# A change to a kernel

A Trainium2 kernel in Tile. Each change is traced through the code before it is run; then its result is given, and at the end why.

## The inputs

The reference program's inputs, by name, type and shape:

~~~text
x: float32 [12500, 256]
src: int32 [200000]
dst: int32 [200000]
L0_gnn_W_pre: float32 [256, 256]
L0_gnn_b_pre: float32 [256]
L0_gnn_W1: float32 [256, 256]
L0_gnn_b1: float32 [256]
L0_gnn_W2: float32 [256, 256]
L0_gnn_b2: float32 [256]
L0_gnn_W_post: float32 [256, 256]
L0_gnn_b_post: float32 [256]
L1_gnn_weight: float32 [256, 256]
L1_gnn_attn_l: float32 [4, 64]
L1_gnn_attn_r: float32 [4, 64]
~~~

## The kernel

This version passes the check below. Parts that the changes do not touch are left out, as marked.

~~~python
from contextlib import ExitStack
import concourse.bass as bass
import concourse.tile as tile
from concourse import mybir
from concourse._compat import with_exitstack
from concourse.masks import make_identity
F32 = mybir.dt.float32
BF16 = mybir.dt.bfloat16
I32 = mybir.dt.int32
AF = mybir.ActivationFunctionType
ALU = mybir.AluOpType
AX = mybir.AxisListType
PSUM = bass.MemoryType.PSUM
DRAM = bass.MemoryType.DRAM
P = 128
# ... lines 16 to 36 left out
):
    nc = tc.nc
    N, D = x.shape
# ... lines 40 to 43 left out
    WN = WT * P
    NW = -(-N // WN)
    NT = NW * WT
    ET = -(-E // P)
    EG = -(-ET // P)
    U = -(-E // (NW * P)) + 2
    assert EG * P >= ET + U and N <= E and D == H * C
# ... lines 51 to 54 left out
    dram = ctx.enter_context(tc.tile_pool(name="dram", bufs=1, space=DRAM))
# ... lines 56 to 80 left out
    with tc.tile_pool(name="prep", bufs=1) as prep:
        full = E // (P * P)
        whole, rest = divmod(E - full * P * P, P)
# ... lines 84 to 154 left out
    with tc.tile_pool(name="deg", bufs=1) as deg:
# ... lines 156 to 169 left out
        for t0 in range(0, ET, B):
# ... lines 171 to 173 left out
            for v, hot, m in ((place, hot_p, P), (tile_of, hot_t, NT)):
                nc.vector.tensor_tensor(hot[:, :n, :],
# ... lines 176 to 183 left out
    def load_x(w, name):
        t = work.tile([P, WT, D], F32, name=name, bufs=3)
        n0, n1 = w * WN, min((w + 1) * WN, N)
# ... lines 187 to 229 left out
    def add_edges(table):
        with tc.tile_pool(name="edges", bufs=2) as ep:
            for w in range(NW):
# ... lines 233 to 235 left out
                end = nc.values_load(bounds[0:1, 1, w:w + 1], min_val=0, max_val=ET,
                                     skip_runtime_bounds_check_because=why)
                with tc.For_i(first, end, U) as t:
                    to = ep.tile([P, U], F32, name="to")
# ... lines 240 to 244 left out
                    for j in range(U):
                        got = ep.tile([P, D], F32, name="got", bufs=16)
                        nc.gpsimd.indirect_dma_start(
                            out=got, out_offset=None, in_=table[:],
                            in_offset=bass.IndirectOffsetOnAxis(ap=frm[:, j:j + 1], axis=0))
                        hot = ep.tile([P, WN], F32, name="hot", bufs=4)
                        nc.vector.tensor_scalar(hot, iota_n, to[:, j:j + 1], None,
                                                op0=ALU.is_equal)
                        for c in range(WT):
                            nc.tensor.matmul(acc[c], hot[:, c * P:(c + 1) * P], got,
# ... lines 255 to 311 left out
    with tc.tile_pool(name="att", bufs=2) as ap:
        for t0 in range(0, NT, G):
# ... lines 314 to 316 left out
            for j in range(g):
                nc.gpsimd.indirect_dma_start(
                    out=xa[:, j, :], out_offset=None, in_=table3[:],
                    in_offset=bass.IndirectOffsetOnAxis(ap=dst_i[:, t0 + j:t0 + j + 1], axis=0))
                nc.gpsimd.indirect_dma_start(
                    out=al[:, j, :], out_offset=None, in_=left,
                    in_offset=bass.IndirectOffsetOnAxis(ap=al_i[:, t0 + j:t0 + j + 1], axis=0))
# ... lines 324 to 346 left out
            n0, n1 = t0 * P, min((t0 + g) * P, N)
# ... lines 348 to 372 left out
):
    nc = tc.nc
    N, D = x.shape
# ... lines 376 to 379 left out
    CE = J * P
    NCH = -(-E // CE)
    NT = -(-N // P)
# ... lines 383 to 391 left out
    DR = D + H
# ... lines 393 to 399 left out
    dram = ctx.enter_context(tc.tile_pool(name="fdram", bufs=1, space=DRAM))
# ... lines 401 to 404 left out
    AC = -(-N // CE)
# ... lines 406 to 413 left out
    KL = 16
# ... lines 415 to 420 left out
    listed = dram.tile([P, KL, 6], F32, name="listed")
    starts = dram.tile([1, NT + KL], I32, name="starts")
    late_hot = dram.tile([P, KL * P], F32, name="late_hot")
    late_end = dram.tile([KL * P, DR], F32, name="late_end")
# ... lines 425 to 456 left out
    ring = ctx.enter_context(ExitStack())
# ... lines 458 to 510 left out
    with tc.tile_pool(name="fprep", bufs=1) as prep:
        LB = 16
        R = 2 * LB
        NL = 2 * LAG + P
        L = 7
# ... lines 516 to 519 left out
        I = J * max(Q)
        BLOCK = 4 * max(CP)
# ... lines 522 to 528 left out
        last = E - (NCH - 1) * CE
        edges = ExitStack()
        rows_p = edges.enter_context(tc.tile_pool(name="frows", bufs=1))
        def load_edges(e, pad, name):
            t = rows_p.tile([NCH, CE], I32, name=name)
            if last < CE:
                nc.vector.memset(t[:, last:], pad)
# ... lines 536 to 539 left out
            nc.sync.dma_start(t[NCH - 1:NCH, :last], e[None, (NCH - 1) * CE:])
# ... lines 541 to 566 left out
        def fetch(n):
            nonlocal fetched
            for k in range(fetched, min(fetched + n, KR)):
                c, j = divmod(k, J)
                nc.gpsimd.indirect_dma_start(
                    out=raw[c][:, j, :D], out_offset=None, in_=x[:],
                    in_offset=bass.IndirectOffsetOnAxis(ap=raw_i[:, k:k + 1], axis=0))
# ... lines 574 to 578 left out
        def load_x():
            g = len(xs)
            n0, n1 = g * G * P, min((g + 1) * G * P, N)
# ... lines 582 to 625 left out
        BQ = P // LB
# ... lines 627 to 702 left out
        with tc.tile_pool(name="fpsum", bufs=2, space=PSUM) as psum, \
# ... lines 704 to 751 left out
            def count_block(k, j0):
                m = min(JB[k], J - j0)
                n, q_n, rows = CP[k], Q[k], J * Q[k]
                hot = prep.tile([P, R * BLOCK], BF16, name="hot_r", bufs=2)
                hot = hot[:, :R * m * n].rearrange("p (r j c) -> p r j c", j=m, c=n)
                near = near_t[:, None, j0:j0 + m, c_of[k]:c_of[k + 1]]
                nc.vector.tensor_tensor(
                    hot, near.to_broadcast([P, R, m, n]),
# ... lines 760 to 762 left out
                for j in range(m):
                    for q in range(q_n):
                        i = (j0 + j) * q_n + q
                        nc.tensor.matmul(parts[k], slide[:, I - 1 - i:I - 1 - i + rows],
                                         hot[:, :, j, q * L:(q + 1) * L], start=(i == 0),
                                         stop=(i == rows - 1))
            def place(k):
# ... lines 770 to 772 left out
                hot = new_hot_n()
                hot = hot[:rows, :L * aw].rearrange("i (l a) -> i l a", a=aw)
                nc.vector.tensor_tensor(hot, a_bf[:rows, k, :, None].to_broadcast([rows, L, aw]),
                                        iota_a[:rows, :, :aw], ALU.is_equal)
                a0, a1 = a_of[k], min(a_of[k] + aw, NA)
                for i in range(a0 // 512, -(-a1 // 512)):
                    b0, b1 = max(a0, i * 512), min(a1, (i + 1) * 512)
                    for l in range(L):
                        nc.tensor.matmul(count[i][:, b0 - i * 512:b1 - i * 512], tiles[:, :, l],
                                         hot[:, l, b0 - a0:b1 - a0], start=False, stop=False,
# ... lines 783 to 788 left out
                for r0, a0 in ((0, w0 * BQ), (R, w0 * BQ - 1)):
                    a, end = max(a0, 0), a0 + nw * BQ
                    while a < end:
                        i, o = divmod(a, 512)
                        m = min(end - a, 512 - o)
# ... lines 794 to 824 left out
            def scale(both):
                nonlocal done
                make_scales()
                g = to_scale.pop(0)
# ... lines 829 to 856 left out
            for s, (k, j0) in enumerate(blocks):
# ... lines 858 to 862 left out
                if due and due[0][0] <= s:
                    norms(due.pop(0)[1])
                    make_scales()
                if late is not None:
# ... lines 867 to 886 left out
            while n_stats < NG or due:
# ... lines 888 to 891 left out
                if due:
                    norms(due.pop(0)[1])
# ... lines 894 to 934 left out
    def check_chunks(work, psum):
        last = E - (NCH - 1) * CE
        far = work.tile([P, 2, NCH], F32, name="far2", bufs=1)
        nc.vector.tensor_reduce(far[:, 0, :], to_t, AX.X, ALU.min)
        c, (n, r) = NCH - 1, divmod(last, P)
# ... lines 940 to 989 left out
    def convolve(ep, table, stride, width, ahead, with_sum, psum, prepare, finish, lacking=False,
# ... lines 991 to 999 left out
        def do(d):
            if d in due:
                due.remove(d)
                if d["fills"]:
                    if taken.get(d["fills"]) is not None:
# ... lines 1005 to 1007 left out
        def run(now=None):
            while due:
                d = min(due, key=lambda d: (d["t"], d["n"]))
                if now is not None and d["t"] > now:
# ... lines 1012 to 1014 left out
        def feed(t):
            if behind and t >= free_at[0] and behind[0][0]():
                _, space, parts = behind.pop(0)
# ... lines 1018 to 1064 left out
        hot_type = F32 if parts is None else BF16
# ... lines 1066 to 1090 left out
        def close(c, acc, t):
# ... lines 1092 to 1095 left out
            def turn(_):
                new_turned(v)
                turn_sums(sb, 0, v)
                if complete[c + 1] > state["w"] and state["next"][1] is not None:
# ... lines 1100 to 1112 left out
            def shift(now):
# ... lines 1114 to 1120 left out
                if w + 1 < NT:
# ... lines 1122 to 1131 left out
                    if rows is None:
# ... lines 1133 to 1135 left out
                    if with_sum:
                        if rows is None:
# ... lines 1138 to 1170 left out
        for t, (c, j) in enumerate(tiles):
# ... lines 1172 to 1177 left out
            if c >= len(raw):
                rows_of = table if parts is None else parts
                nc.gpsimd.indirect_dma_start(
                    out=got, out_offset=None,
                    in_=rows_of[:(NT - TW) * P, :] if some else rows_of[:],
                    in_offset=bass.IndirectOffsetOnAxis(
# ... lines 1184 to 1188 left out
            many = 1 if parts is None else 3
# ... lines 1190 to 1248 left out
    def list_late(pool, psum, ps):
# ... lines 1250 to 1307 left out
        def which():
            late = v["late"] = pool.tile([P, NT], F32, name="is_late", bufs=1)
            nc.vector.tensor_scalar(late, v["f"][:, :, 3], float(LATE), None, op0=ALU.is_ge)
            nc.vector.scalar_tensor_tensor(late[:, NT - 1:], lane, float(N - (NT - 1) * P),
# ... lines 1312 to 1350 left out
        def last_one():
            last = pool.tile([P, NT], F32, name="is_last", bufs=1)
            nc.vector.scalar_tensor_tensor(last, v["pos"], v["all"][:, 1:2], v["late"],
                                           op0=ALU.is_equal, op1=ALU.mult)
            some = pool.tile([P, 6, NT], F32, name="of_last", bufs=1)
            nc.vector.tensor_tensor(some, v["f"].rearrange("p t f -> p f t"),
                                    last[:, None, :].to_broadcast([P, 6, NT]), ALU.mult)
            v["of_last"] = pool.tile([P, 6], F32, name="last_f", bufs=1)
            nc.vector.tensor_reduce(v["of_last"], some, AX.X, ALU.add)
        def hots(b):
            t = slice(b * G, (b + 1) * G)
            v["hot", b] = hot = pool.tile([P, G, P], BF16, name="list_h", bufs=2)
            nc.vector.tensor_tensor(hot, ps["iota"][:, None, :].to_broadcast([P, G, P]),
# ... lines 1364 to 1370 left out
        def put(b):
            if b == 0:
                v["list"] = bank()
            for j in range(G):
                nc.tensor.matmul(v["list"][:, :KL * 6], v["hot", b][:, j, :],
# ... lines 1376 to 1397 left out
            nc.vector.tensor_copy(v["ends"], v["l"][:, :, 4])
        def spans():
            pt = v["pt"] = bank()
            nc.tensor.matmul(pt[:, :KL], v["ones"][0:1, :], v["ends"][0:1, :], start=True,
                             stop=True)
        def spanned():
            first = pool.tile([P, KL], F32, name="first_l", bufs=1)
            nc.vector.tensor_scalar(first, v["pt"][:, :KL], float((XW - 1) * P), None,
                                    op0=ALU.min)
            nc.vector.tensor_copy(v["at"][:, NT:], first[0:1, :])
            nc.vector.tensor_tensor(v["l"][:, :, 4], v["ends"], first, ALU.subtract)
            ok = pool.tile([P, 4], F32, name="ok_l", bufs=1)
            nc.vector.tensor_reduce(ok[:, 0:1], v["l"][:, :, 4], AX.X, ALU.min)
            nc.vector.tensor_scalar(ok[:, 0:1], ok[:, 0:1], 0.0, None, op0=ALU.is_ge)
            nc.vector.tensor_reduce(ok[:, 1:2], v["l"][:, :, 4], AX.X, ALU.max)
            nc.vector.tensor_scalar(ok[:, 1:2], ok[:, 1:2], float(P - 1), None, op0=ALU.is_le)
            room = pool.tile([P, KL], F32, name="room", bufs=1)
            for k, lim in enumerate(LIMITS):
                if k == 0 or lim != LIMITS[k - 1]:
                    nc.vector.tensor_scalar(room[:, k:], v["l"][:, k:, 0],
                                            float(min(lim * P, N) - 1), None, op0=ALU.is_le)
                    nc.vector.tensor_scalar(v["l"][:, k:, 1], v["l"][:, k:, 0],
                                            float(min(lim * P, N) - 1), None, op0=ALU.min)
            nc.vector.tensor_reduce(ok[:, 2:3], room, AX.X, ALU.min)
            nc.vector.tensor_reduce(ok[:, 3:4], ok[:, :3], AX.X, ALU.min)
            v["ok_l"] = ok[:, 3:4]
            nc.sync.dma_start(listed, v["l"])
            nc.sync.dma_start(starts, v["at"])
        def total():
            pt = v["pt"] = bank()
            nc.tensor.matmul(pt[:1, 0:1], v["ok_l"], v["ones"][:, 0:1], start=True, stop=True)
        def verdict():
            nc.vector.tensor_tensor(kept_n, kept_n, v["pt"][:1, 0:1], ALU.add)
            nc.vector.tensor_scalar(bad_row, kept_n, -1.0, float(NCH + 1 + NT + 1 + P),
                                    op0=ALU.mult, op1=ALU.add)
        parts = [begin, None, split_src, split_dst, turn, turned, fields, which, count, counts,
                 before, places, last_one]
        for b in range(NG):
            parts += [lambda b=b: hots(b), None, lambda b=b: put(b)]
        parts += [take, spread, fill, spans, spanned, total, verdict]
        spread_out = []
        for part in parts:
            spread_out += [part, None]
        return [(lambda: done1["w"] >= 11, len(spread_out), spread_out)]
    done1, banks = {"w": 0}, {}
    def give(iota_p, rest):
        banks["iota"], banks["rest"] = iota_p, rest
    with tc.tile_pool(name="psum1", bufs=1, space=PSUM) as psum, \
            tc.tile_pool(name="edges1", bufs=1) as ep, \
            tc.tile_pool(name="fwork1", bufs=2) as work, \
            tc.tile_pool(name="flate1", bufs=1) as late:
        attn = load_late(late)
        convolve(ep, table1, D1, D + 1, 4, True, psum, lambda w: prepare1(work, w),
                 lambda w, b, s, pre, _: finish1(work, psum, w, b, s, pre), raw=raw,
                 rows_p=late, behind=list_late(late, psum, banks), consts=give)
    ring.close()
    rows_p = ctx.enter_context(tc.tile_pool(name="fgots2", bufs=1))
    ap = ctx.enter_context(tc.tile_pool(name="fatt", bufs=1))
    l_all = ap.tile([P, NT, H], F32, name="l_all")
    al = ap.tile([P, NT, H], F32, name="al_all")
    ends = ap.tile([P, NT, CH], F32, name="ends_all")
    late_l = ap.tile([P, KL, 6], F32, name="late_l")
    late_i = ap.tile([P, 2, KL], I32, name="late_i")
    at_i = ap.tile([1, NT + KL], I32, name="starts_i")
    hi_t = ap.tile([P, NT], F32, name="hi_t")
    node = ap.tile([P, 1], F32, name="node_q")
    head = ap.tile([P, H], F32, name="head_q")
    pick = ap.tile([G * H, G, P], F32, name="pick")
    mixes = ap.tile([P, 2 * G, C], F32, name="mixes")
    done2, seen = {"w": 0, "x": 0}, set()
    def mark(key, w):
        seen.add((key, w))
        while (key, done2[key]) in seen:
            done2[key] += 1
    sets = {}
    def prepare2(work, w):
        n = min(P, N - w * P)
        rb = work.tile([P, P], F32, name="rb", bufs=3)
        nc.sync.dma_start(rb, roots[w:w + 1, :].rearrange("a p -> (a p)").partition_broadcast(P))
        xb = work.tile([P, D], F32, name="fxb", bufs=3)
# ... lines 1478 to 1483 stand in the diff
        def in_bank(name, other, shape, n, bufs):
            if w + 1 < NT:
                return psum.tile([P, 512], F32, name=name, bufs=1)[:, :n]
            t = psum.tile(shape, F32, name=other, bufs=bufs)
            return (t.rearrange("p a b -> p (a b)") if len(shape) > 2 else t)[:, :n]
        def fills(name, bank):
            return bank if w + 1 < NT else name + "_last"
        def d():
            pz = in_bank("fX", "facc", [P, D], D, 2)
            pz = v["pz"] = pz.rearrange("p (k n) -> p k n", k=KC)
            for m in range(KC):
                for k in range(KC):
                    nc.tensor.matmul(pz[:, m, :], wb[:, k, m * P:(m + 1) * P], buf[:, k, :P],
                                     start=(k == 0), stop=(k == KC - 1))
        def e():
            y = work.tile([P, KC, P], F32, name="fy", bufs=1)
            for m in range(KC):
                nc.vector.scalar_tensor_tensor(y[:, m, :], v["root"], b2c[:, m:m + 1],
                                               v["pz"][:, m, :], op0=ALU.mult, op1=ALU.add)
            v["z"] = work.tile([P, KC, P], F32, name="fz", bufs=2)
            nc.scalar.activation(v["z"], y, AF.Relu)
            nc.vector.tensor_add(v["x"], v["x"], bias)
        def f():
            po = v["po"] = in_bank("fX", "facc", [P, D], D, 2)
            for m in range(KC):
                nc.tensor.matmul(po, v["z"][:, m, :], wo[:, m, :], start=(m == 0),
                                 stop=(m == KC - 1))
        def g():
            x2 = v["x2"] = work.tile([P, D], F32, name="fx2", bufs=3)
            nc.vector.scalar_tensor_tensor(x2, v["po"], dinv[:, w:w + 1], v["x"],
                                           op0=ALU.mult, op1=ALU.add)
            nc.sync.dma_start(kept_x[w * P:(w + 1) * P, :], x2)
            st = work.tile([P, 6], F32, name="st2")
            nc.vector.bn_stats(st, x2)
            mv = v["mv"] = work.tile([P, 2], F32, name="mv2")
            nc.vector.bn_aggr(mv, st)
            v["sc"] = work.tile([P, 1], F32, name="sc2")
            nc.scalar.activation(v["sc"], mv[:, 1:2], AF.Sqrt, bias=eps)
            mark("x", w)
        def h():
            nc.vector.reciprocal(v["sc"], v["sc"])
            v["nb"] = work.tile([P, 1], F32, name="nb2")
            nc.vector.scalar_tensor_tensor(v["nb"], v["mv"][:, 0:1], -1.0, v["sc"],
                                           op0=ALU.mult, op1=ALU.mult)
            v["h"] = work.tile([P, D], F32, name="h2")
            nc.scalar.activation(v["h"], v["x2"], AF.Relu, bias=v["nb"], scale=v["sc"])
        def i():
            pt = v["pt2"] = in_bank("fY", "fturn", [P, 2 * KC, P], KC * P, 1)
            for k in range(KC):
                nc.tensor.transpose(pt[:, k * P:(k + 1) * P], v["h"][:, k * P:(k + 1) * P], ident)
        def k():
            v["ht"] = work.tile([P, KC, P], F32, name="ht2")
            nc.scalar.activation(v["ht"].rearrange("p k n -> p (k n)"), v["pt2"], AF.Copy)
        d0 = 0 if w < XW else DR
        def q():
            px = v["px"] = in_bank("fY", "behind", [P, 512], DA - d0, 2)
            for k in range(KC):
                nc.tensor.matmul(px, v["ht"][:, k, :], wg[:, k, d0:],
                                 start=(k == 0), stop=(k == KC - 1))
        def r():
            if w < XW:
                xa = work.tile([P, DR], F32, name="fxa", bufs=1)
                nc.scalar.activation(xa, v["px"][:, :DR], AF.Copy)
                nc.scalar.dma_start(table_r[w * P:(w + 1) * P, :], xa)
            nc.scalar.activation(l_all[:, w, :], v["px"][:, DR - d0:], AF.Copy)
            mark("w", w)
        return [(6, d, fills("fpz", "fX")), (8, e, None), (12, f, fills("fpo", "fX")),
                (14, g, None), (16, h, None), (20, i, fills("fpt", "fY")), (22, k, None),
                (26, q, fills("fpx", "fY")), (28, r, None)]
    def softmax(s, m, share=None):
        n, k = s.shape[1], (share if share is not None else s)
        def scores():
            nc.vector.scalar_tensor_tensor(s, s, SLOPE, s, op0=ALU.mult, op1=ALU.max)
            nc.vector.tensor_reduce(m, s, AX.X, ALU.max)
            nc.vector.tensor_sub(s, s, m[:, :, None].to_broadcast([P, n, H]))
            nc.scalar.activation(s, s, AF.Exp)
        def shares():
            nc.vector.tensor_reduce(m, s, AX.X, ALU.add)
            nc.vector.reciprocal(m, m)
            nc.vector.tensor_mul(k, s, m[:, :, None].to_broadcast([P, n, H]))
        return scores, shares
    def store_out(t0, n, res):
        n0, n1 = t0 * P, min((t0 + n) * P, N)
# ... lines 1567 to 1572 left out
    def attend(psum):
# ... lines 1574 to 1586 left out
        def hot_of(row, col):
            hot = new_hot()
            nc.vector.scalar_tensor_tensor(hot, row, 0.0, banks[col].to_broadcast([P, HE]),
                                           op0=ALU.subtract, op1=ALU.is_equal)
            return hot
# ... lines 1592 to 1598 left out
        def late_hots(b):
# ... lines 1600 to 1610 left out
            def keep():
                o = new_hot()[:, :4 * P]
                nc.scalar.activation(o, v["p"], AF.Copy)
                nc.sync.dma_start(late_hot[:, b * 4 * P:(b + 1) * 4 * P], o)
            return [equal, None, turn, None, keep, None]
        def late_ends(k):
# ... lines 1617 to 1632 left out
            def keep():
                o = v["h"][:, 2 * P:2 * P + DR]
                nc.scalar.activation(o, v["p"][:, :DR], AF.Copy)
                nc.sync.dma_start(late_end[k * P:(k + 1) * P, :], o)
            return [load, None, turn, turned, product, keep]
        def alpha_r(b):
            v = {}
            t = slice(b * G, (b + 1) * G)
            def load():
                v["row"] = row_of(rel_rows, b, "rel_all", 2)
            def equal():
                v["h"] = hot_of(v["row"], "node")
# ... lines 1645 to 1655 left out
        def alpha_l(s, b):
            w0, w1 = STAGES[s]
            nw, v, t = w1 - w0, {}, slice(b * G, (b + 1) * G)
            def load():
                v["row"] = row_of(lo_rows, b, "lo_all", 1)
            def equal():
                v["h"] = hot_of(v["row"], "lane")
# ... lines 1663 to 1689 left out
        def group(b):
# ... lines 1691 to 1715 left out
                return f
            def weigh(j0, j1):
                def f():
                    e = slice(j0 * P, j1 * P)
                    nc.vector.scalar_tensor_tensor(v["w"][:, e], v["rel"][:, e], node,
                                                   v["p"][:, :(j1 - j0) * P], op0=ALU.is_equal,
                                                   op1=ALU.mult)
                return f
            def mix():
                v["p"] = bank()[:, :G * C].rearrange("p (t c) -> p t c", c=C)
                for j in range(G):
                    nc.tensor.matmul(v["p"][:, j, :], v["w"][:, j * P:(j + 1) * P],
                                     ends[:, b * G + j, :C], start=True, stop=True)
            def end():
                if whole:
                    add_mix(b * G, G, v["kept"], v["p"])
                else:
                    o = b * G - LATE
                    nc.scalar.activation(mixes[:, o:o + G, :], v["p"], AF.Copy)
            return [load, None, equal, product, taken, lambda: v["soft"][0](),
                    lambda: v["soft"][1](), turn, turned, over(0, 4), weigh(0, 4), over(4, G),
                    weigh(4, G), mix, end]
        def rest(t0, n):
            v = {}
            def load():
                v["kept"] = load_kept(t0, n)
            def end():
                add_mix(t0, n, v["kept"], mixes[:, t0 - LATE:t0 - LATE + n, :])
            return [load, None, None, end]
        def begin():
            nc.sync.dma_start(late_l, listed)
            nc.sync.dma_start(at_i, starts)
            part = ap.tile([P, NT], I32, name="part_2")
            nc.vector.tensor_scalar(part, src_t[:, :AC, :].rearrange("p c j -> p (c j)"),
                                    P.bit_length() - 1, None, op0=ALU.arith_shift_right)
            nc.vector.tensor_copy(hi_t, part)
            q_i = ap.tile([P, 2], I32, name="q_i")
            nc.vector.tensor_copy(q_i[:, 0:1], lane)
            nc.vector.tensor_scalar(q_i[:, 1:2], q_i[:, 0:1], H - 1, None, op0=ALU.bitwise_and)
            nc.vector.tensor_scalar(q_i[:, 0:1], q_i[:, 0:1], H.bit_length() - 1, None,
                                    op0=ALU.arith_shift_right)
            nc.vector.tensor_copy(node, q_i[:, 0:1])
            of_head = ap.tile([P, 1], F32, name="of_head")
            nc.vector.tensor_copy(of_head, q_i[:, 1:2])
            nc.vector.tensor_scalar(head, iota_w[:, :H], of_head, None, op0=ALU.is_equal)
            nc.vector.tensor_copy(banks["node"], node)
        def picked():
            nc.vector.tensor_copy(late_i, late_l[:, :, 0:2].rearrange("p k i -> p i k"))
            for j in range(G):
                nc.scalar.activation(pick[:, j, :].rearrange("k (n h) -> k n h", h=H),
                                     ident[:G * H, None, j * H:(j + 1) * H]
                                     .to_broadcast([G * H, NB, H]), AF.Copy)
        items.append((when("w", 1), 4, [begin, None, picked, None]))
        for t in range(0, NT, G):
            items.append((when("w", XW), G, [lambda t=t + i: ends_of_tile(t) for i in range(G)]))
        for b in range(NG):
            items.append((when("w", XW), 4, alpha_r(b)))
        for b in range(KL // 4):
            items.append((when("w", XW), 6, late_hots(b)))
        for k in range(KL):
            items.append((when("w", XW), 4, late_ends(k)))
        for s in range(len(STAGES) - 1):
            for b in range(NG):
                items.append((when("w", STAGES[s][1]), 4, alpha_l(s, b)))
        for b in range(NG):
            items.append((when("w", LATE), 8, group(b)))
        for t0, n in ((LATE, G), (LATE + G, 4), (LATE + G + 4, 3)):
            items.append((when("x", t0 + n), 1, rest(t0, n)))
        return items
    def give2(iota_p, rest):
        give(iota_p, rest)
        banks["lane"], banks["node"] = rest[:, 0:1], rest[:, 1:2]
        nc.vector.tensor_copy(banks["lane"], lane)
    assert NT - LATE == 2 * G
    def tail_begins():
        def room(n):
            t = rows_p.tile([P, J, 3 * D], BF16, name="fgot", bufs=3)
            return t.rearrange("p j d -> p (j d)").bitcast(F32)[:, :n]
        sets["end"] = room(KL * DR).rearrange("p (k d) -> p k d", d=DR)
        sets["hot"] = room(KL * P)
# ... lines 1796 to 1807 stand in the diff
                break
            nc.gpsimd.indirect_dma_start(
                out=sets["x"][:, k, :], out_offset=None, in_=kept_x[:min(LIMITS[k] * P, N), :],
                in_offset=bass.IndirectOffsetOnAxis(ap=late_i[:, 1, k:k + 1], axis=0))
            sets["n"] = k + 1
    work = ctx.enter_context(tc.tile_pool(name="fwork2", bufs=2))
    ep = ctx.enter_context(tc.tile_pool(name="edges2", bufs=1))
    with tc.tile_pool(name="psum2", bufs=1, space=PSUM) as psum:
        convolve(ep, table2, D, D, 3, False, psum, lambda w: prepare2(work, w),
                 lambda w, b, s, pre, bias: finish2(work, psum, w, b, pre, bias), True,
                 rows_p=rows_p, behind=attend(psum), at_end=tail_begins, consts=give2,
                 parts=parts2)
        fetch_x(NT)
    with tc.tile_pool(name="apsum", bufs=1, space=PSUM) as psum:
        heads = sets["end"].rearrange("p k (h c) -> p k h c", h=H)
        s = ap.tile([P, KL, H], F32, name="tail_s")
        z = [psum.tile([P, 8, NLW, H], F32, name="tail_z", bufs=KL // 8) for b in range(KL // 8)]
        for k in range(KL):
            nc.tensor.matmul(z[k // 8][:, k % 8, :, :], sets["hot"][:, k * P:(k + 1) * P],
                             l_all[:, LATE:, :], start=True, stop=True)
        for b, p in enumerate(z):
            k = slice(b * 8, (b + 1) * 8)
            nc.vector.tensor_tensor(p, p, sets["mask"][:, k, :, None]
                                    .to_broadcast([P, 8, NLW, H]), ALU.mult)
            nc.vector.tensor_reduce(s[:, k, :], p.rearrange("p k w h -> p k h w"), AX.X, ALU.add)
        nc.vector.tensor_add(s, s, heads[:, :, :, C])
        share = psum.tile([P, KL, H], F32, name="tail_share")
        for f in softmax(s, ap.tile([P, KL], F32, name="tail_m"), share):
            f()
        k0 = 0
        for n in [2, 2] + [4] * ((KL - 4) // 4):
            k = slice(k0, k0 + n)
            near = psum.tile([P, 2, 512], F32, name="tail_near", bufs=2)
            near = near.rearrange("p a b -> p (a b)")[:, :n * D]
            near = near.rearrange("p (k h c) -> p k h c", h=H, c=C)
            nc.vector.tensor_mul(near, heads[:, k, :, :C],
                                 share[:, k, :, None].to_broadcast([P, n, H, C]))
            mix = psum.tile([P, 4, C], F32, name="tail_mix")[:, :n, :]
            nc.vector.tensor_reduce(mix, near.rearrange("p k h c -> p k c h"), AX.X, ALU.add)
            res = sets["x"][:, k, :].rearrange("p k (h c) -> p k h c", h=H)
# ... lines 1848 to 1857 stand in the diff
    with tc.tile_pool(name="flag", bufs=1) as flag:
        bad = flag.tile([1, 1], I32, name="bad")
        with ExitStack() as ctx:
            with tc.manual_schedule():
                fast_path(ctx, tc, bad, *args)
        n_bad = nc.values_load(bad[0:1, 0:1], min_val=0, max_val=1 << 20,
                               skip_runtime_bounds_check_because="a count of chunks")
        with tc.If(n_bad > 0):
            with ExitStack() as ctx:
                general_path(ctx, tc, *args)
_INS = ['x', 'src', 'dst', 'L0_gnn_W_pre', 'L0_gnn_b_pre', 'L0_gnn_W1', 'L0_gnn_b1', 'L0_gnn_W2',
        'L0_gnn_b2', 'L0_gnn_W_post', 'L0_gnn_b_post', 'L1_gnn_weight', 'L1_gnn_attn_l',
        'L1_gnn_attn_r']
_OUTS = [((12500, 256), 'float32')]
def kernel(**inputs):
    import numpy as _np
    import concourse.bacc as _bacc
    from concourse.bass_utils import run_bass_kernel_spmd as _run
    nc = _bacc.Bacc("TRN2", target_bir_lowering=False, num_devices=1)
    arrays, args = {}, []
    for name in _INS:
        a = _np.ascontiguousarray(inputs[name])
        arrays[f"in_{name}_dram"] = a
        args.append(nc.dram_tensor(f"in_{name}_dram", a.shape, mybir.dt.from_np(a.dtype), kind="ExternalInput").ap())
    for i, (shape, dtype) in enumerate(_OUTS):
        dt = mybir.dt.from_np(_np.dtype(dtype))
        args.append(nc.dram_tensor(f"out_{i}_dram", shape, dt, kind="ExternalOutput").ap())
    with tile.TileContext(nc) as tc:
        kernel_body(tc, *args)
    r = _run(nc, [arrays], core_ids=[0])
    return r.results[0]["out_0_dram"]
~~~

## The check

Each version is built for the chip and then run in the instruction-level simulator with its race detector on. The run must end, and the outputs must be finite and agree with the reference within bounds. A version can fail by a data race, a semaphore race, a deadlock, NaN or inf, wrong values, a read of memory that it has not written, or a refusal by the build. The simulator fills memory that was never written with NaN and refuses most reads of bytes that still belong to an earlier tile. Tile gives a tile its slot at its first write; tiles of one tag take their slots in the order in which the code first writes them, while other ready work may be reordered; a deadlock over slots is found when the kernel is built.

## Change 1, to the kernel above

~~~diff
--- before.py
+++ after.py
@@ -1478,6 +1478,9 @@
         if n < P:
             nc.vector.memset(xb, 0.0)
         nc.sync.dma_start(xb[:n, :], x[w * P:w * P + n, :])
+        if w + 1 == NT:
+            sets["last"] = True
+            late_loads()
         return rb, xb
     def finish2(work, psum, w, buf, pre, bias):
         v = {"root": pre[0], "x": pre[1]}
@@ -1796,12 +1799,15 @@
         t = room(KL * (D + NLW))
         sets["x"] = t[:, :KL * D].rearrange("p (k d) -> p k d", d=D)
         sets["mask"] = t[:, KL * D:].rearrange("p (k w) -> p k w", w=NLW)
-        nc.sync.dma_start(sets["hot"], late_hot)
-        nc.sync.dma_start(sets["end"], late_end[:].rearrange("(k p) d -> p k d", p=P))
+        late_loads()
         nc.vector.tensor_tensor(sets["mask"], iota_w[:, None, LATE:NT].to_broadcast([P, KL, NLW]),
                                 late_l[:, :, 3:4].to_broadcast([P, KL, NLW]), ALU.is_equal)
         assert done2["x"] >= LATE + G
         fetch_x(LATE + G)
+    def late_loads():
+        if "hot" in sets and sets.pop("last", False):
+            nc.sync.dma_start(sets["hot"], late_hot)
+            nc.sync.dma_start(sets["end"], late_end[:].rearrange("(k p) d -> p k d", p=P))
     def fetch_x(most):
         for k in range(sets.get("n", 0), KL):
             if LIMITS[k] > most:
@@ -1848,10 +1854,12 @@
             nc.vector.tensor_tensor(res, res, mix[:, :, None, :].to_broadcast([P, n, H, C]),
                                     ALU.add)
             for i in range(k0, k0 + n):
-                nc.gpsimd.indirect_dma_start(
+                put = nc.gpsimd.indirect_dma_start(
                     out=out[:], out_offset=bass.IndirectOffsetOnAxis(ap=late_i[:, 0, i:i + 1],
                                                                      axis=0),
-                    in_=sets["x"][:, i, :], in_offset=None)
+                    in_=sets["x"][:, i, :], in_offset=None, bounds_check=N - 1, oob_is_err=False)
+                tc.declare_no_dep(put.ins, group="put", reason="each row is listed once")
+                tc.add_to_no_dep_group("put", put.ins)
             k0 += n
 def kernel_body(tc, *args):
     nc = tc.nc
~~~

### Trace

1. The hunks in order.
   - Hunk 1, `prepare2`: for the last window it sets `sets["last"]` and calls `late_loads()` after the `xb` load on the sync queue.
   - Hunk 2, `tail_begins`: the two loads of `late_hot` and `late_end` into `sets["hot"]` and `sets["end"]` (tag `fgot`, 3 slots) move into `late_loads`, behind a condition.
   - Hunk 3, the tail scatters: each gets `bounds_check=N - 1, oob_is_err=False`, is declared free of dependence on group `"put"`, and then joins that group. This touches DRAM `out`, `late_i[:, 0, i]` and `sets["x"][:, i, :]`.

2. Are the names bound? `late_loads` is a local function of the same enclosing body as `prepare2` and `tail_begins`, and it is defined before `convolve(ep, table2, ...)` runs either callback. `sets = {}` stands before `prepare2`. This closes.

3. Are the loads issued exactly once? The condition is `"hot" in sets and sets.pop("last", False)`. If the last `prepare2` comes first, `"hot"` is absent, the `and` stops before the pop, and `"last"` stays True. `tail_begins` then sets `"end"` and `"hot"`, and its call issues both loads. If `tail_begins` comes first, the pop returns False and nothing is issued. The last `prepare2` then sets `"last"` and issues both. Either way there is one issue, and it comes before the `apsum` pool. This closes for both orders.

4. Can the loads now precede the writes of `late_hot` and `late_end`? They need `"hot"` in `sets`, and only `tail_begins` puts it there. They are therefore never earlier in program order than before. The writes, `nc.sync.dma_start(late_hot[:, ...], o)` and its `late_end` twin, keep their places, and Tile tracks the dependence. This closes.

5. Does the order of first writes in tag `fgot` change? In the old order `hot` was first, `end` second, and the tile holding `mask` and `x` third. If the last `prepare2` comes after `tail_begins`, the order becomes `mask`/`x`, `hot`, `end`.
   - There are three tiles and three slots, so none of them evicts another.
   - The old `mask` write on the vector queue had to wait for the youngest of the three gather tiles. Everything that tile's readers needed from the vector engine was therefore already ahead of it.
   - The new `mask` write waits for the oldest tile, which is earlier.
   - The `end` load on sync now waits for the youngest tile, but it stands later in the program, behind the last `rb` and `xb` loads.
   - Later `kept_x` stores queue behind it. The producers for that gather tile were already ahead of `tail_begins`, so no cycle is visible.

   The body of `convolve` is left out, but the old third-slot wait bounds the case.

6. Are `sets["hot"]` and `sets["end"]` written before use? The matmul reading `sets["hot"][:, k * P:(k + 1) * P]` and the add of `heads[:, :, :, C]` follow `convolve`. Step 3 gives one load of each before that. This closes.

7. Hunk 3, the bound. The destination has N = 12500 rows, so the bound is 12499. Could padding entries lie past it and be skipped? `spanned` tests `v["l"][:, k:, 0]` against `float(min(lim * P, N) - 1)`, and the minimum over `room` enters `ok`. `verdict` counts it, and a failure sends the run to the general path. On the fast path every one of the KL·P = 16·128 = 2048 entries is thus at most 12499. The bound drops nothing, padding included.

8. Hunk 3, the claim `"each row is listed once"`. How many late nodes exist? `NT` = 98. The calls `(LATE, G), (LATE + G, 4), (LATE + G + 4, 3)` cover G + 7 windows, and `NT - LATE == 2 * G`, so G = 7 and LATE = 84. The list has 2048 places. A node is late if field 3 is at least 84. With that field near uniform over 98 windows, about 12500·14/98 ≈ 1786 nodes qualify, leaving roughly 260 places over.

9. What fills the remaining places? `last_one` marks the node whose `pos` equals `v["all"][:, 1:2]` and sums its six fields into `v["of_last"]`. After `take` and `spread` comes a part named `fill`. The body of `fill` is left out. The printed use of the last node's six fields, together with step 7's demand that every entry be a valid row, points to empty places repeating the last late node. If the places are filled in order of `pos`, about 1786 nodes end inside column 13, since 13·128 = 1664 and 14·128 = 1792. Columns 14 and 15 would then be all padding naming one row.

10. Trips of the scatter loop. The groups are n = 2, 2, 4, 4, 4. The first trip has k0 = 0 and puts 0 and 1; a middle trip has k0 = 4 and puts 4 to 7; the last has k0 = 12 and puts 12 to 15. Puts 0 and 1 name different rows, so dropping their order is harmless. Puts 14 and 15 would both write the last late node's row, as would the padded end of put 13. Before the change, Tile's write-after-write dependence on `out` made each put wait for the one before.

11. What orders them now? `tc.declare_no_dep(put.ins, group="put", ...)` removes that dependence, and no other wait joins one put to the next. All are issued from gpsimd, but the Trainium skill's page on DMA says that two DMAs through the same engine or queue are not ordered, and that only a completion semaphore orders them. Consecutive puts in a group of four have all their inputs ready after one `res` add, so 14 and 15 can be in flight together. The repeated entries carry equal data, so values would survive, but the two writes of the same bytes remain unordered.

12. Do other orders survive? The group holds only puts, so the waits on the `res` add, on the gather of `sets["x"]`, and on earlier `store_out` writes to `out` are not named in the waiver. Calling `declare_no_dep` before the group has its first member depends on the builder and is not shown. No new on-chip space is taken.

13. Weighing. The load move closes for both callback orders. The scatter hunk rests on a statement that the padding appears to contradict, and its added bound skips no padding. The first failure forecast is a data race between late puts on one row of `out`. The doubt lies in the unseen `fill` and in whether the detector accepts the declared waiver.

Verdict before the run: it fails with a data race (chance of passing: 42 in 100).

### Result

The version failed with a data race.

~~~text
RaceCondition: Single-core race (core 0)
WRITE(out_0_dram) without proper synchronization with prior op WRITE(out_0_dram) that updates DMASW3_49 to 6320, but this WRITE only waited on DMASW3_49 >= 6304. Both are SDMA packets (numbered per (queue, engine) ring, over the whole run, in the order their producers registered them): prior is packets on SWDGE queue 0 (qPoolDynamic) engines 2,3,4,5,6,7,8,9,10,11,12,13,14,15 (#3155 on engine 0); current is packets on SWDGE queue 0 (qPoolDynamic) engines 0,1,2,3,4,5,6,7,8,9,10,11,12,13,14,15 (#3156 on engine 0): the two DMAs spray these bytes over their engines differently (or the simulator doe [cut]
Prior Instruction I-30789 :  PL DMACopy wait:S[DMASW3_49]>=6304 out=[dt.float32@out_0_dram_set:[[256, 12500], [1, 256]]] in=[dt.float32@fgot_30532_set+3328:[[5376, 128], [1, 256]], dt.int32@late_i_12455_set+13:[[32, 128], [1, 1]], R[Pool_val_12499_30787]] queue=qPoolDynamic mode=Copy oob_is_err=False cce_op=AluOpType.bypass single_packet=False ant_dge_precooked=False  update:S[DMASW3_49]+=16
Current Instruction I-30792 :  PL DMACopy wait:S[DMASW4_49]>=6304 out=[dt.float32@out_0_dram_set:[[256, 12500], [1, 256]]] in=[dt.float32@fgot_30532_set+3584:[[5376, 128], [1, 256]], dt.int32@late_i_12455_set+14:[[32, 128], [1, 1]], R[Pool_val_12499_30790]] queue=qPoolDynamic mode=Copy oob_is_err=False cce_op=AluOpType.bypass single_packet=False ant_dge_precooked=False  update:S[DMASW4_49]+=16
~~~

## Trying a fix

Steps 9 to 11 found it: source offsets 3328 and 3584 are columns 13 and 14, whose DMAs I-30789 and I-30792 share a padded row. The put in column 14 waits on DMASW4_49, not on DMASW3_49 reaching 6320. Later copies must leave the bounds.

~~~diff
--- before.py
+++ after.py
@@ -1797,7 +1797,8 @@
         sets["end"] = room(KL * DR).rearrange("p (k d) -> p k d", d=DR)
         sets["hot"] = room(KL * P)
-        t = room(KL * (D + NLW))
+        t = room(KL * (D + NLW + 6))
         sets["x"] = t[:, :KL * D].rearrange("p (k d) -> p k d", d=D)
-        sets["mask"] = t[:, KL * D:].rearrange("p (k w) -> p k w", w=NLW)
+        sets["mask"] = t[:, KL * D:KL * (D + NLW)].rearrange("p (k w) -> p k w", w=NLW)
+        sets["prev"] = t[:, KL * (D + NLW):]
         late_loads()
         nc.vector.tensor_tensor(sets["mask"], iota_w[:, None, LATE:NT].to_broadcast([P, KL, NLW]),
@@ -1827,4 +1828,6 @@
     with tc.tile_pool(name="apsum", bufs=1, space=PSUM) as psum:
         heads = sets["end"].rearrange("p k (h c) -> p k h c", h=H)
+        nc.sync.dma_start(sets["prev"], listed[P - 1:P, :, :].rearrange("a k f -> (a k f)")
+                          .partition_broadcast(P))
         s = ap.tile([P, KL, H], F32, name="tail_s")
         z = [psum.tile([P, 8, NLW, H], F32, name="tail_z", bufs=KL // 8) for b in range(KL // 8)]
@@ -1842,4 +1845,10 @@
             f()
         k0 = 0
+        prev = sets["prev"].rearrange("p (k f) -> p k f", f=6)
+        nc.vector.tensor_tensor(prev[:, 1:, 1], late_l[:, 1:, 0], prev[:, :KL - 1, 0],
+                                ALU.is_equal)
+        nc.vector.scalar_tensor_tensor(prev[:, 1:, 1], prev[:, 1:, 1], float(N),
+                                       late_l[:, 1:, 0], op0=ALU.mult, op1=ALU.add)
+        nc.vector.tensor_copy(late_i[:, 0, 1:], prev[:, 1:, 1])
         for n in [2, 2] + [4] * ((KL - 4) // 4):
             k = slice(k0, k0 + n)
~~~

An entry equal to lane 127 of the preceding column is a padded copy; adding N puts it past 12499, so the bound drops it and columns 14 and 15 no longer touch the last row. Column 13 keeps it. The tile needs 16 * 276 = 4416 of 5376 floats. This assumes that the list fills column by column, as clean puts 0 to 12 suggest. The doubt is how a wholly skipped scatter is treated. Chance of passing: 76 in 100.

The patched version passed the check.

The run confirms that the patched version passes, with `late_loads` and the unordered puts kept; it was not run on a chip. The patch cures the fault across puts and gives up only the padded copies' writes, for one more load and an index computation. The pass bears out that, of the entries which clashed across puts, those of the later put equal lane 127 of the column before. That later columns hold only copies, and that the list fills by column, is still a guess at the left-out `fill`. Copies within column 13 likely still repeat a row inside one DMA, as they would have before the change; the patch does not touch them.

## Why change 1 failed

The rule that decides is in the Trainium skill's DMA page: neither a shared engine nor a shared queue orders the writes of two DMAs, and the full completion count of the first, not a part of it, shows that its data has landed. Before the change, Tile's write-after-write dependence on `out` supplied that wait. The waiver is sound only if no two puts name the same row, or if some other wait orders those that do.

On a chip the failing version's writes would be unordered too. If the shared row carries equal data, as the padding suggests, either order leaves the right value, so harm there is not settled; not run.

The trace in hindsight. The forecast was right. Step 11 decided it, with steps 8 and 9 placing the first padding near the end of column 13; the reported pair fits that count. Recounted: 14 · 128 = 1792, 16 · 128 = 2048, and 12500 · 14/98 ≈ 1786 all stand.

Steps 8 and 9 rested on an even spread of late nodes and on the unseen `fill`; step 5 rested on an unseen `convolve` body. The result settles that the waiver does not silence the detector, the doubt in step 13, and that two puts share bytes. The call order that step 12 left open was no bar: the version was built and ran as far as the race. Step 7 holds for the failing version, where the bound skipped nothing; the patched version moves entries past it. The patched version keeps `late_loads`, so the move closed in steps 3 to 6 did no harm under the check.

To carry over. When a change waives the dependence between indirect scatters into one tensor, check that the indices which the bound does not drop are distinct across all the scatters, padding entries included, or that another wait orders the scatters that share one. A shared queue does not order their writes.
